# A change to a kernel

A Trainium2 kernel in raw Bass. Each change is traced through the code before it is run; then its result is given, and at the end why.

## The inputs

From the reference program:

~~~python
kernel_name = 'mk_cond_resid_d2_seqx_r2_552d44'
~~~

The reference program's inputs, by name, type and shape:

~~~text
x: float32 [4, 1024, 512]
itok_B_0_15: int32 [4]
itok_B_0_2: int32 [4]
L0_cond_fc1_w: float32 [2048, 512]
L0_cond_fc1_b: float32 [2048]
L0_cond_fc2_w: float32 [384, 2048]
L0_cond_fc2_b: float32 [384]
L0_cond_experts_w: float32 [16, 128, 2048]
L0_cond_experts_b: float32 [16, 128]
L1_cond_W1: float32 [512, 128]
L1_cond_b1: float32 [128]
L1_cond_v: float32 [128]
~~~

## The kernel

This version passes the check below. Parts that the changes do not touch are left out, as marked.

~~~python
import concourse.bass as bass
from concourse import mybir
from contextlib import ExitStack
NB, SEQ, D = 4, 1024, 512
HID, SHARED, PART = 2048, 384, 128
A = 128
P = 128
TT = 512
HC, DC, OC = HID // P, D // P, D // P
CH = SEQ // P
CT = TT // P
NEG = -1.0e30
GROUPS = 4
OUTS = 4
# ... lines 15 to 23 left out
PAIRS = HC // 2
KH = DC // 2
W = KH * P
A11, A12, S3, A22, S1, S2, S4 = range(7)
B11, B21, B22, T1, T2, T3, T4 = range(7)
BLOCKS = 7
P1, P5, P6, P3, P7, P2, P4 = range(7)
W_OF = {P1: A11, P5: S1, P6: S2, P3: S4, P7: S3, P2: A12, P4: A22}
X_OF = {P1: B11, P5: T1, P6: T2, P3: B22, P7: T3, P2: B21, P4: T4}
X_USER = {x: p for p, x in X_OF.items()}
# ... lines 34 to 44 stand in the diff
PLAIN_W = [A11, A21, A12, A22]
UNITS = 2 * HC
# ... lines 47 to 49 left out
POST_P = {(0, 2): [("ysum", oc) for oc in range(OC)], (1, 0): [("x1", oc) for oc in range(OC)], (1, 1): [("attn",)],
          (1, 2): [("xn", 0), ("xn", 1)], (2, 0): [("score",), ("xn", 2)], (2, 1): [("xn", 3), ("stats",)],
          (2, 2): [("bc", 0)], (3, 0): [("bc", 1), ("expE",), ("expPW", 0)], (3, 1): [("sums",), ("sums1",)],
          (4, 0): [("expPW", 1)], (4, 1): [("den", 0, CH), ("pool", 0)], (4, 2): [("pool", 1)],
          (5, 0): [("pool", 2), ("pool", 3)], (5, 1): [("pool", 4)], (5, 2): [("pool", 5)], (6, 0): [("pool", 6)],
# ... lines 55 to 65 stand in the diff
              ("den", 0, BC)] + [("pool", c) for c in range(BC)] + [("den", BC, CH)] + [("pool", c) for c in range(BC, CH)]
def body(kind):
    rows, job = {}, 0
    def numbered(tasks):
        nonlocal job
        out = []
        for task in tasks:
            out.append((task, job))
            job += task[0] in BANK
        return out
    if kind == "tail":
        rows["p", 0, 0] = numbered(TAIL_ORDER)
        return rows, job
    for p in range(PAIRS):
        for k in range(3):
            own = (POST_P if kind == "loop" else FIRST_P).get((p, k), [])
# ... lines 82 to 88 stand in the diff
TAIL, _ = body("tail")
BODIES = {"first": FIRST, "loop": LOOP, "tail": TAIL}
JB, JB_TAIL = 2, 4
assert J % JB == 0 and (J0 + (NB - 1) * J) % JB == 0
def job_of(kind, b, pos):
    return pos if kind == "first" else b * J + (J0 - J + pos)
def bank_of(kind, pos):
    return pos % JB_TAIL if kind == "tail" else (pos if kind == "first" else J0 + pos) % JB
# ... lines 97 to 101 left out
    return next(pos for (where, _, _), tasks in BODIES[kind].items() for k, pos in tasks if where == place and k == task)
# ... lines 103 to 107 left out
def build(nc, x, tok_e, tok_t, fc1_w, fc2_w, exp_w, exp_b, W1, biases, out):
# ... lines 109 to 111 left out
    with ctx:
# ... lines 113 to 120 left out
        def sem(name):
            return ctx.enter_context(nc.semaphore(name))
        w1s = nc.dram_tensor("w1s", (PAIRS, P, BLOCKS, 2, W), f32, kind="Internal").ap()
# ... lines 124 to 126 left out
        w1c = sb("w1c", [P, BLOCKS, 2, W], f32r)
# ... lines 128 to 165 left out
        xr = [xra[:, 0, :], xra[:, 1, :], xrb[:, 0, :], xrb[:, 1, :]]
        exr = exth[:, 0, :]
        xnhf, xnlf = over("xnh", "stageh", CH), over("xnl", "stagel", CH)
        w1raw = [xnhf[:, 4 + 2 * i:6 + 2 * i, :].rearrange("p a (j n) -> p (a j) n", j=2) for i in range(2)]
# ... lines 170 to 173 left out
        xhead = [hst[:, 8 + i, :] for i in range(4)]
# ... lines 175 to 181 left out
        xr_in, xhead_in = [sem(f"xr_in{i}") for i in range(4)], [sem(f"xhead_in{i}") for i in range(4)]
        xres_in = [sem(f"xres_in{i}") for i in range(OC)]
        w1raw_in, w2raw_in = [sem(f"w1raw_in{i}") for i in range(2)], [sem(f"w2raw_in{i}") for i in range(4)]
        w1_in, w1_out = [sem(f"w1_in{g}") for g in range(4)], [sem(f"w1_out{g}") for g in range(4)]
        w2_in, w2_out = [sem(f"w2_in{i}") for i in range(W2R)], [sem(f"w2_out{i}") for i in range(W2R)]
        ex_in, ex_out = sem("ex_in"), [sem(f"ex_out{i}") for i in range(2)]
        bias_in, expb_in, W1_in, type_in = sem("bias_in"), sem("expb_in"), sem("W1_in"), sem("type_in")
        out_put = [sem(f"out_put{i}") for i in range(OUTS)]
        const_done, mask_done = sem("const_done"), sem("mask_done")
        gstep = sem("gstep")
        vz_done = sem("vz_done")
        job_done = sem("job_done")
        bank_read = [sem(f"bank_read{i}") for i in range(JB_TAIL)]
        fc1_done, fc2_done = sem("fc1_done"), sem("fc2_done")
        snap_done, add_done, gelu_done = sem("snap_done"), sem("add_done"), sem("gelu_done")
        hshi, hslo = sem("hshi"), sem("hslo")
        w1hi, w1lo, w2hi, w2lo = sem("w1hi"), sem("w1lo"), sem("w2hi"), sem("w2lo")
        exhi, exlo = sem("exhi"), sem("exlo")
# ... lines 200 to 206 stand in the diff
        passed = sem("passed")
        Ehi, Elo = sem("Ehi"), sem("Elo")
        PWhi, Plo, Wlo = sem("PWhi"), sem("Plo"), sem("Wlo")
        sumhi = sem("sumhi")
        rd_done, row_sum, xfull_done = sem("rd_done"), sem("row_sum"), sem("xfull_done")
        NCHAIN, DIAG = 10, 3
        def wait(eng, s, value):
            if not (isinstance(value, int) and value <= 0):
                eng.wait_ge(s, value)
        def wait_used(eng, kind, b, pos):
            eng.wait_ge(bank_read[bank_of(kind, pos)], bank_turn(kind, b, pos) + 1)
        def gate(eng, s, value):
            wait(eng, s, value)
            eng.sem_inc(passed, 1)
# ... lines 221 to 227 left out
        def products(b, p, i):
            return b * (PAIRS * 7) + (p * 7 + i + 1)
        def steps(b, p, per, more):
            return b * (PAIRS * per) + (p * per + more)
# ... lines 232 to 238 stand in the diff
            return b * NX + (i + 1)
        def x_ready(kind, x_, k):
            return HEAD_SPLITS.index((x_, k)) if kind == "first" else k * BLOCKS + X_SPLITS.index(x_)
# ... lines 242 to 245 left out
        def _(sp):
            def x_rows(b, d, t):
                return batch_of(x, b)[:, d * P:(d + 1) * P, t * TT:(t + 1) * TT].rearrange("o p n -> (o p) n")
            def load_x(b, k, j):
                i, t = X_BLOCK_ROWS[j]
                sp.dma_start(xr[j], x_rows((b + 1) % NB, i * KH + k, t)).then_inc(xr_in[j], 16)
            def load_residual(b, t, oc):
                sp.dma_start(x1T[:, oc, :], x_rows(b, oc, t)).then_inc(xres_in[oc], 16)
            def load_w1(b, p, g):
                lo_, hi_, i = W_GROUPS[g]
                gate(sp, fc1_done, products(b, p, i))
                sp.dma_start(w1c[:, lo_:hi_, :, :].bitcast(f32), w1s[(p + 1) % PAIRS][:, lo_:hi_, :, :]).then_inc(w1_in[g], 16)
# ... lines 258 to 262 left out
            def load_w1raw(p):
                lo_ = 2 * p % HC
                sp.dma_start(w1raw[p % 2].rearrange("p (a j) n -> p a j n", a=2),
                             fc1_w[:, lo_:lo_ + 2, :].rearrange("p a (j n) -> p a j n", j=2)).then_inc(w1raw_in[p % 2], 16)
            def load_w2raw(n, e):
                sp.dma_start(w2raw[n % 4][:, 0:SHARED], fc2_w[:, n, :]).then_inc(w2raw_in[n % 4], 16)
                sp.dma_start(w2raw[n % 4][:, SHARED:D], batch_of(exp_w, e)[:, :, n, :].rearrange("o p n -> (o p) n")
                             ).then_inc(w2raw_in[n % 4], 16)
# ... lines 271 to 277 stand in the diff
                sp.dma_start(w2s[n], w2c[:, slot, :, 0:SHARED].bitcast(f32)).then_inc(w2_out[slot], 16)
                sp.dma_start(exs[0, n], w2c[:, slot, :, SHARED:D].bitcast(f32)).then_inc(w2_out[slot], 16)
            def load_ex(b, k, e):
                gate(sp, exlo, b * 4 + k)
                sp.dma_start(exr.rearrange("p (c n) -> p c n", c=4),
                             batch_of(exp_w, e)[:, :, 4 * k:4 * k + 4, :].rearrange("o p c n -> (o p) c n")
                             ).then_inc(ex_in, 16)
            def put_ex(b, k):
                gate(sp, exlo, b * 4 + (k + 1))
                tiles = slice(4 * (k % 2), 4 * (k % 2) + 4)
                for i, part_ in enumerate((Ph, Pl)):
                    sp.dma_start(batch_of(exs, b + 1)[:, 4 * k:4 * k + 4, :, i, :].rearrange("o c p n -> p (o c) n"),
                                 part_[:, tiles, :].bitcast(f32)).then_inc(ex_out[k % 2], 16)
            def put_rows(kind, b, tasks):
                for task, pos in tasks:
# ... lines 293 to 295 left out
                    rows = last_rows[:, c, :] if kind == "tail" else oo[:, c % OUTS, :]
                    if kind == "tail":
                        sp.wait_ge(bank_read[bank_of(kind, pos)], bank_turn(kind, b, pos) + 1)
                    else:
                        gate(sp, row_sum, b * CH + (c + 1 - CH))
                    sp.dma_start(batch_of(out, b - 1)[:, c * P:(c + 1) * P, :].rearrange("o p n -> (o p) n"), rows
                                 ).then_inc(out_put[c % OUTS], 16)
            def expert_of(b):
                return sp.value_load(batch_of(tok_e, b).rearrange("(o n) -> o n", o=1), min_val=0, max_val=exp_w.shape[0] - 1)
            def first_step(p, e, e1):
# ... lines 306 to 377 stand in the diff
                            load_residual(b, 1, oc)
                    if u == 14:
                        for i in range(2):
                            gate(sp, ex_out[i], b * 64 + 64)
                    gate(sp, fc2_done, units(b, n, OC, OC))
                    if kind == "first" and n + 4 - HC < HC:
                        sp.wait_ge(w2_out[n % W2R], 32 * ((n + 4 - HC) // W2R + 1))
                    load_w2(b + (n + 4) // UNITS, (n + 4) % UNITS)
            def part(kind, b):
# ... lines 387 to 392 left out
                e1 = expert_of((b + 1) % NB)
                for p in range(PAIRS):
                    if kind == "first":
                        first_step(p, e, e1)
                    else:
                        loop_step(b, p, e1)
                second_half(kind, b)
            def load_x_head(j, k):
# ... lines 401 to 411 stand in the diff
            run(sp, part)
            for i in range(OUTS):
                sp.wait_ge(out_put[i], 16 * NB * CH // OUTS)
            for i in range(4):
                sp.wait_ge(xr_in[i], 16 * (2 * NB + 1))
                sp.wait_ge(w1_in[i], 16 * ((NB - 1) * PAIRS + 1))
            for i in range(2):
                sp.wait_ge(ex_out[i], 64 * NB)
# ... lines 420 to 422 left out
        def _(pool):
# ... lines 424 to 433 left out
            def sum_w1(p):
                raw = w1raw[p % 2]
                pool.wait_ge(w1raw_in[p % 2], 16 * (p // 2 + 1))
                wait(pool, w1lo, 4 * p - 2 if p > 1 else 0)
                nc.gpsimd.tensor_tensor(wS[:, 0, :], raw[:, 2, :], raw[:, 3, :], ALU.add).then_inc(w1sum, 1)
                pool.wait_ge(w1sum, 4 * p + 1 - 4)
                nc.gpsimd.tensor_tensor(wS[:, 1, :], wS[:, 0, :], raw[:, 0, :], ALU.subtract).then_inc(w1sum, 1)
                pool.wait_ge(w1sum, 4 * p + 2 - 4)
# ... lines 442 to 489 stand in the diff
                e = pool.value_load(tok_e[b:b + 1].rearrange("(o n) -> o n", o=1), min_val=0, max_val=exp_b.shape[0] - 1)
                pool.dma_start(bcol[:, R_EXP + b:R_EXP + b + 1], batch_of(exp_b, e).rearrange("o p -> p o")).then_inc(expb_in, 16)
# ... lines 492 to 505 left out
            for gr in range(GROUPS):
                rows = slice(32 * gr, 32 * gr + 32)
# ... lines 508 to 523 left out
            before_masks, per_mask = counted[0], 10
            for p in range(4, PAIRS + 1):
# ... lines 526 to 533 stand in the diff
                    made[0] += 1
                    ins.then_inc(gstep, 1)
                    gate(pool, gstep, b * per_mask + (before_masks - per_mask + made[0]))
                gate(pool, type_in, b * 16)
# ... lines 538 to 540 left out
                then(nc.gpsimd.tensor_tensor(tyf[:, 3:4], tyf[:, 1:2], tyf[:, 2:3], ALU.add))
# ... lines 542 to 547 left out
                nc.gpsimd.tensor_tensor(TM[:, :], TM[:, :], K0[:, :], ALU.add).then_inc(mask_done, 1)
                if kind == "tail":
                    pool.wait_ge(hslo, units(NB - 1, HC + CH))
                    for c in range(CH):
                        if c >= CT:
                            wait_used(pool, kind, b, at(kind, "p", ("xn", c % CT)))
                        nc.gpsimd.tensor_tensor(xfull[:, c, :], xnh[:, c, :].bitcast(f32), xnl[:, c, :].bitcast(f32),
                                                ALU.add).then_inc(xfull_done, 1)
                    return
                for p in range(PAIRS):
                    for k in range(3):
                        for task, pos in LOOP["p", p, k]:
                            if task[0] == "pool":
                                c = task[1]
# ... lines 562 to 569 stand in the diff
            def three(ps, ah, al, bh, bl, first, last, onto=False):
                nc.tensor.matmul(ps, ah, bh, start=first, stop=False, skip_group_check=onto)
                nc.tensor.matmul(ps, ah, bl, start=False, stop=False, skip_group_check=onto)
                return nc.tensor.matmul(ps, al, bh, start=False, stop=last, skip_group_check=onto)
            def product(kind, b, p, i):
                bank, w, x_, g = hA if i in IN_A else hF, W_OF[i], X_OF[i], GROUP_OF[i]
                if kind == "first":
                    pe.wait_ge(w1lo, 4 * p + g + 1)
                else:
                    pe.wait_ge(w1_in[g], b * (16 * PAIRS) + 16 * (p + 1 - PAIRS))
                if i == P1:
                    wait(pe, gelu_done, steps(b, p, 4, 0))
                elif i == P5:
                    wait(pe, add_done, stage(b, p, 0))
# ... lines 584 to 587 left out
                for k in range(KH):
                    if p == (kind == "first"):
                        pe.wait_ge(xlo, splits_of_x(b, x_ready(kind, x_, k)))
                    cols = slice(k * P, (k + 1) * P)
                    last = three(bank[:, :], w1c[:, w, 0, cols], w1c[:, w, 1, cols], xch[:, x_, k, :], xcl[:, x_, k, :],
                                 k == 0 and i in (P1, P5, P2), k == KH - 1, i not in (P1, P5, P2))
                last.then_inc(fc1_done, 1)
            def plain_pair():
                for i, (w, x_, m) in enumerate(PLAIN):
                    pe.wait_ge(w1lo, PLAIN_W.index(w) + 1)
                    for k in range(KH):
# ... lines 599 to 604 left out
                        last = three(hp[m][:, :], w1c[:, w, 0, cols], w1c[:, w, 1, cols], xh, xl, i < 4 and k == 0, i >= 4 and k == KH - 1)
# ... lines 606 to 623 left out
            def job(kind, b, place, task, pos):
# ... lines 625 to 629 left out
                if task[0] == "xn":
# ... lines 631 to 634 left out
                    for i in range(OC):
                        last = nc.tensor.transpose(bank[:, i * P:(i + 1) * P], x1T[:, i, c * P:(c + 1) * P], ident[:, :])
                elif task[0] == "attn":
                    if kind == "first":
                        pe.wait_ge(W1lo, 1)
                    for dc in range(DC):
                        pe.wait_ge(x1lo, T * OC + (dc + 1))
                        last = three(bank[:, :], W1h[:, dc, :], W1l[:, dc, :], x1h[t][:, dc, :], x1l[t][:, dc, :],
                                     dc == 0, dc == DC - 1)
                elif task[0] == "score":
# ... lines 645 to 647 left out
                    for i in range(CT):
                        last = nc.tensor.matmul(bank[0:CH, 0:P], vz[:, t * CT + i, :], th[t][:, i * P:(i + 1) * P],
# ... lines 650 to 662 left out
                elif task[0] == "sums":
                    pe.wait_ge(Elo, b)
                    wait_used(pe, kind, b, at(kind, place, ("xn", CT - 1)))
                    for c in range(CH):
                        nc.tensor.matmul(bank[:, :], E4[:, c, :], xnh[:, c, :], start=(c == 0), stop=False)
                        last = nc.tensor.matmul(bank[:, :], E4[:, c, :], xnl[:, c, :], start=False, stop=(c == CH - 1))
                elif task[0] == "sums1":
                    last = nc.tensor.matmul(bank[:, 0:2], E1[:, :, :].rearrange("p g c -> p (g c)"), ones2[:, :],
                                            start=True, stop=True)
                elif task[0] == "den":
# ... lines 673 to 676 left out
                    for c in range(c0, c1):
# ... lines 678 to 680 left out
                        last = nc.tensor.matmul(two, Ws[:, c, :], B1s[:, :], start=False, stop=True)
                elif task[0] == "pool":
                    c = task[1]
                    three(bank[:, :], Ph[:, c, :], Pl[:, c, :], xnh[:, c, :], xnl[:, c, :], True, False)
                    last = nc.tensor.matmul(bank[:, :], Ws[:, c, :], Bs[:, :], start=False, stop=True)
# ... lines 686 to 729 left out
        def _(act):
            def hi(out_, in_):
                return nc.scalar.activation(out_, in_, ACT.Copy)
            def split_w1(p, g):
                lo_, hi_, i = W_GROUPS[g]
                raw = wS[:, 0:3, :] if g == 1 else w1raw[p % 2][:, lo_:hi_, :]
                if g in (0, 2):
                    act.wait_ge(w1raw_in[p % 2], 16 * (p // 2 + 1))
                else:
                    act.wait_ge(w1sum, 4 * p + (3 if g == 1 else 4) - 4)
                if p > 1:
                    act.wait_ge(fc1_done, products(0, p - 1, i))
                    act.wait_ge(w1_out[g], 16 * (p - 1))
                elif g != 1:
# ... lines 744 to 750 stand in the diff
                act.wait_ge(w2raw_in[n % 4], 32 * (n // 4 + 1))
                if n >= W2R:
                    act.wait_ge(fc2_done, units(0, n - W2R, OC, OC))
                    act.wait_ge(w2_out[slot], 32 * (n // W2R))
                hi(w2c[:, slot, 0, :], w2raw[n % 4]).then_inc(w2hi, 1)
            def snap(kind, b, p, i):
                bank, to, order = {P1: (hA, gb[:, 0, :], 1), P5: (hF, hst[:, 2 * p + 1, :], 2), P6: (hA, hst[:, 2 * p, :], 3)}[i]
# ... lines 758 to 764 left out
                elif p >= 4 and p < 6:
                    act.wait_ge(xlo, NX)
                act.wait_ge(fc1_done, products(b, p, i))
                hi(to, bank[:, :]).then_inc(snap_done, 1)
            def gelu(b, p, order):
                m = 2 * p + (order in (2, 4))
                tile = {1: hst[:, 2 * p, :], 2: hst[:, 2 * p + 1, :], 3: gb[:, 0, :], 4: gb[:, 1, :]}[order]
                if order < 4:
                    act.wait_ge(add_done, stage(b, p, order))
                else:
                    act.wait_ge(fc1_done, products(b, p, P4))
                    wait(act, hslo, units(b, 2 * p, 1, 0))
                nc.scalar.activation(tile, hA[:, :] if order == 4 else tile, ACT.Gelu, bias=bcol[:, R_FC1 + m:R_FC1 + m + 1]
                                     ).then_inc(gelu_done, 1)
            def gelu_plain(m):
                tile, done = [(gb[:, 0, :], 4), (gb[:, 1, :], 5), (hst[:, 0, :], 6), (hst[:, 1, :], 7)][m]
# ... lines 781 to 791 stand in the diff
                before, m = hs_before(b, n)
                wait(act, fc2_done, units(before, m, OC, OC))
                hi(hs[:, n % HSR, 0, :], tile).then_inc(hshi, 1)
            def task_part(kind, b, place, task, pos):
# ... lines 796 to 799 left out
                if task[0] == "xc":
                    k, x_ = task[1] // BLOCKS, X_SPLITS[task[1] % BLOCKS]
# ... lines 802 to 808 stand in the diff
                    k = task[1]
                    act.wait_ge(ex_in, b * 64 + 16 * (k + 1))
                    if k == 0:
                        act.wait_ge(xlo, splits_of_x(b, NX - 1))
                    wait(act, ex_out[k % 2], b * 64 + 32 * (k // 2))
                    hi(Ph[:, 4 * (k % 2):4 * (k % 2) + 4, :].rearrange("p c n -> p (c n)"), exr).then_inc(exhi, 1)
                elif task[0] == "W1":
                    act.wait_ge(W1_in, 16)
                    hi(W1h[:, :, :].rearrange("p c a -> p (c a)"), W1raw).then_inc(W1hi, 1)
                elif task[0] == "x1":
                    oc = task[1]
                    act.wait_ge(ysum, T * OC + (oc + 1))
# ... lines 821 to 824 left out
                    hi(x1h[t][:, oc, :], x1T[:, oc, :]).then_inc(x1hi, 1)
# ... lines 826 to 835 left out
                elif task[0] == "expPW":
# ... lines 837 to 841 left out
                    act.wait_ge(ex_out[h], b * 64 if kind == "tail" else b * 64 + 64)
# ... lines 843 to 846 left out
                elif task[0] == "sums":
                    hi(Bs[:, :], bank[:, :]).then_inc(sumhi, 1)
                elif task[0] == "sums1":
                    hi(B1s[:, :], bank[:, 0:2]).then_inc(sumhi, 1)
            def step(kind, b, p):
                def tasks(k):
# ... lines 853 to 869 stand in the diff
                gelu(b, p, 1)
                gelu(b, p, 2)
                if kind == "first":
                    split_w2(2 * p + 1)
                tasks(1)
                gelu(b, p, 3)
                split_h(b, 2 * p)
# ... lines 877 to 882 left out
            def part(kind, b):
# ... lines 884 to 887 left out
                for p in range(PAIRS):
                    step(kind, b, p)
                for u in range(HC):
                    split_h(b, HC + u)
                    for task, pos in BODIES[kind]["u", u, 0]:
                        task_part(kind, b, "u", task, pos)
            def split_head(x_, k):
                src, landed = (xr, xr_in) if k == 0 else (xhead, xhead_in)
# ... lines 896 to 902 stand in the diff
                act.wait_ge(landed[1], 16)
                hi(b12h[:, k, :], src[1]).then_inc(b12hi, 1)
            split_plain(A11)
            split_head(B11, 0)
            split_head(B11, 1)
            split_plain(A21)
# ... lines 909 to 911 left out
            split_head(B21, 0)
            split_head(B21, 1)
            split_plain(A22)
            split_head(B22, 0)
# ... lines 916 to 936 stand in the diff
            def lo(out_, in_, hi_):
                return nc.vector.tensor_tensor(out_, in_, hi_.bitcast(f32), ALU.subtract)
            def task_part(kind, b, place, task, pos):
                t, T = half_of(place, b)
                bk = bank_of(kind, pos)
# ... lines 942 to 948 stand in the diff
                elif task[0] == "ex":
                    k = task[1]
                    dve.wait_ge(exhi, b * 4 + (k + 1))
                    tiles = slice(4 * (k % 2), 4 * (k % 2) + 4)
                    lo(Pl[:, tiles, :].rearrange("p c n -> p (c n)"), exr, Ph[:, tiles, :].rearrange("p c n -> p (c n)")
                       ).then_inc(exlo, 1)
                elif task[0] == "W1":
# ... lines 956 to 963 left out
                elif task[0] == "ysum":
                    oc = task[1]
# ... lines 966 to 973 left out
                elif task[0] == "x1":
                    oc = task[1]
# ... lines 976 to 1006 left out
                elif task[0] == "expE":
# ... lines 1008 to 1010 left out
                    for gr in range(GROUPS - 1):
                        last = nc.vector.tensor_copy(diagonal[:, 32 * gr:32 * gr + (CH - 1) * (P + 1) + 1:P + 1], Ef[:, :])
# ... lines 1013 to 1039 left out
                elif task[0] == "pool":
                    c = task[1]
                    if c >= OUTS and kind != "tail":
                        dve.wait_ge(out_put[c % OUTS], b * (16 * CH // OUTS) + 16 * (c // OUTS - CH // OUTS))
                    if c == 0 or kind == "tail" and c == BC:
                        dve.wait_ge(rd_done, b + c // BC)
                    if kind == "tail":
                        dve.wait_ge(xfull_done, c + 1)
                        nc.vector.scalar_tensor_tensor(last_rows[:, c, :], bank[:, :], rd[:, c:c + 1], xfull[:, c, :],
                                                       ALU.mult, ALU.add).then_inc(used, 1)
# ... lines 1050 to 1055 stand in the diff
            def maxima(b):
                nc.vector.tensor_tensor_scan(G8[:, P - 1::-1], s8[:, P - 1::-1], s8[:, P - 1::-1], NEG, ALU.max, ALU.max
# ... lines 1058 to 1060 left out
            def row_maxima(b):
                nc.vector.tensor_tensor(Ef[:, :], st[:, 0:CH], st[:, CH:2 * CH], ALU.subtract).then_inc(chain, 1)
# ... lines 1063 to 1070 left out
            def split_w1(p, g):
                lo_, hi_, _ = W_GROUPS[g]
                raw = wS[:, 0:3, :] if g == 1 else w1raw[p % 2][:, lo_:hi_, :]
                dve.wait_ge(w1hi, 4 * p + g + 1)
                lo(w1c[:, lo_:hi_, 1, :], raw, w1c[:, lo_:hi_, 0, :]).then_inc(w1lo, 1)
            def split_w2(n):
                slot = n % W2R
                dve.wait_ge(w2hi, n + 1)
                lo(w2c[:, slot, 1, :], w2raw[n % 4], w2c[:, slot, 0, :]).then_inc(w2lo, 1)
            def add(b, p, order):
                tile, bank, i = {1: (hst[:, 2 * p, :], hF, P3), 2: (hst[:, 2 * p + 1, :], hA, P7), 3: (gb[:, 0, :], hF, P2)}[order]
                dve.wait_ge(fc1_done, products(b, p, i))
                dve.wait_ge(snap_done, stage(b, p, 3))
                nc.vector.tensor_tensor(tile, bank[:, :], tile, ALU.add).then_inc(add_done, 1)
            def split_h(b, n):
                s = n % HC
                tile = gb[:, s % 2, :] if n < HC else hst[:, s, :]
                dve.wait_ge(hshi, units(b, n, 1, 1))
                lo(hs[:, n % HSR, 1, :], tile, hs[:, n % HSR, 0, :]).then_inc(hslo, 1)
            def step(kind, b, p):
                def tasks(k):
# ... lines 1092 to 1110 stand in the diff
                add(b, p, 3)
                split_h(b, 2 * p)
                split_h(b, 2 * p + 1)
                if kind == "first":
                    split_w1(p + 1, 2)
                    split_w1(p + 1, 3)
                tasks(2)
# ... lines 1118 to 1128 left out
            def split_plain(w):
                dve.wait_ge(w1hi, PLAIN_W.index(w) + 1)
                lo(w1c[:, w, 1, :], w1raw[0][:, w, :], w1c[:, w, 0, :]).then_inc(w1lo, 1)
            def split_head(x_, k):
                src = xr if k == 0 else xhead
                dve.wait_ge(xhi, HEAD_SPLITS.index((x_, k)) + 1)
                lo(xcl[:, x_, k, :], src[X_TILE[x_]], xch[:, x_, k, :]).then_inc(xlo, 1)
# ... lines 1136 to 1178 stand in the diff
    import concourse.bacc as bacc
    from concourse.bass_utils import run_bass_kernel_spmd
    by = {name: np.asarray(a) for name, a in inputs.items()}
    columns = lambda a: a.reshape(-1, P).T
    fc1_w = by["L0_cond_fc1_w"].reshape(HC, P, DC, P).transpose(3, 0, 2, 1).reshape(P, HC, D)
# ... lines 1184 to 1201 left out
~~~

## The check

Each version is built for the chip and then run in the instruction-level simulator with its race detector on. The run must end, and the outputs must be finite and agree with the reference within bounds. A version can fail by a data race, a semaphore race, a deadlock, NaN or inf, wrong values, a read of memory that it has not written, or a refusal by the build. The simulator fills memory that was never written with NaN and refuses most reads of bytes that still belong to an earlier tile.

## Change 1, to the kernel above

~~~diff
--- before.py
+++ after.py
@@ -34,11 +34,11 @@
 IN_A = (P1, P6, P7, P4)
 W_GROUPS = [(0, 1, P1), (4, 7, P3), (1, 2, P2), (2, 4, P4)]
 GROUP_OF = {P1: 0, P5: 1, P6: 1, P3: 1, P7: 3, P2: 2, P4: 3}
-X_SPLITS = [B11, B21, B22, T1, T3, T2, T4]
+X_SPLITS = [B11, T1, B22, T3, T2, B21, T4]
 X_TILE = {B11: 0, B21: 2, B22: 3, T1: 0, T3: 1, T2: 3, T4: 2}
 X_BLOCK_ROWS = [(0, 0), (0, 1), (1, 0), (1, 1)]
 HEAD_SPLITS = [(x, k) for x in (B11, B21, B22, T1, T2, T3, T4) for k in range(KH)]
-HEAD_SUMS = [T1, T3, T2, T4]
+X_SUMS = [T1, T3, T2, T4]
 NX = BLOCKS * KH
 A21, B12 = S3, T1
 PLAIN = [(A11, B11, 0), (A21, B11, 1), (A11, B12, 2), (A21, B12, 3), (A12, B21, 0), (A22, B21, 1), (A12, B22, 2), (A22, B22, 3)]
@@ -55,11 +55,13 @@
           (6, 1): [("pool", 7)]}
 POST_U = {1: [("ysum", oc) for oc in range(OC)], 2: [("x1", 0)], 3: [("x1", 1)], 4: [("x1", 2)], 5: [("x1", 3)],
           6: [("attn",)], 7: [("xn", 0)], 8: [("xn", 1)], 9: [("xn", 2)], 10: [("xn", 3)], 11: [("score",)]}
-PREP_U = {0: [0, 1], 2: [2], 3: [3], 4: [4], 5: [5], 6: [6], 8: [7], 9: [8, 9], 10: [10], 11: [11], 12: [12], 13: [13]}
+PREP_U = {0: [("xc", 0), ("xs", 0)], 2: [("xc", 1), ("xs", 1)], 3: [("xc", 2)], 4: [("xc", 3), ("xs", 2)],
+          5: [("xc", 4), ("xc", 5)], 6: [("xs", 3)], 7: [("xc", 6)], 8: [("xc", 7), ("xs", 4)], 9: [("xc", 8), ("xs", 5)],
+          10: [("xc", 9)], 11: [("xc", 10), ("xs", 6)], 12: [("xc", 11), ("xc", 12)], 13: [("xs", 7)], 14: [("xc", 13)]}
 EX_P = [(0, 0), (0, 1), (1, 1), (1, 2)]
 EX_FIRST = [(2, 1), (3, 1), (4, 1), (5, 1)]
-FIRST_P = {(2, 0): [("W1",)]}
-X_LOADS = {5: (1, 4), 6: (0, 5), 7: (2, 6), 8: (3, 6)}
+FIRST_P = {(6, 0): [("W1",)]}
+X_LOADS = {5: ((0, 1), 3, 2), 7: ((3,), 4, 3), 8: ((2,), 6, 3)}
 TAIL_ORDER = [("ysum", 0), ("x1", 0), ("ysum", 1), ("x1", 1), ("ysum", 2), ("x1", 2), ("ysum", 3), ("x1", 3),
               ("attn",), ("xn", 0), ("score",), ("xn", 1), ("stats",),
               ("expE",), ("xn", 2), ("xn", 3), ("bc", 0), ("bc", 1), ("sums",), ("sums1",), ("expPW", 0), ("expPW", 1),
@@ -82,7 +84,7 @@
             ex = EX_P if kind == "loop" else EX_FIRST
             rows["p", p, k] = numbered([("ex", i) for i, place in enumerate(ex) if place == (p, k)] + own)
     for u in range(HC):
-        rows["u", u, 0] = numbered(POST_U.get(u, []) + [("xc", i) for i in PREP_U.get(u, [])])
+        rows["u", u, 0] = numbered(POST_U.get(u, []) + PREP_U.get(u, []))
     return rows, job
 FIRST, J0 = body("first")
 LOOP, J = body("loop")
@@ -200,7 +202,7 @@
         w1sum = sem("w1sum")
         W1hi, W1lo = sem("W1hi"), sem("W1lo")
         xsum, hsum, xhi, xlo, xnhi = sem("xsum"), sem("hsum"), sem("xhi"), sem("xlo"), sem("xnhi")
-        b12hi, b12lo = sem("b12hi"), sem("b12lo")
+        b12hi, b12lo, plain_in = sem("b12hi"), sem("b12lo"), sem("plain_in")
         ysum, x1hi, x1lo = sem("ysum"), sem("x1hi"), sem("x1lo")
         chain = sem("chain")
         exp_done = sem("exp_done")
@@ -232,7 +234,7 @@
         def stage(b, p, more):
             return b * (PAIRS * 3) + (p * 3 + more - 3)
         def sums_of_x(b, i):
-            return b * 8 + (4 + i + 1)
+            return b * 8 + (i + 1)
         def units(b, n, per=1, more=0):
             return b * (UNITS * per) + (n * per + more)
         def splits_of_x(b, i):
@@ -271,7 +273,8 @@
             def put_w1(p, g):
                 lo_, hi_, _ = W_GROUPS[g]
                 sp.wait_ge(w1lo, 4 * p + g + 1)
-                sp.dma_start(w1s[p % PAIRS][:, lo_:hi_, :, :], w1c[:, lo_:hi_, :, :].bitcast(f32)).then_inc(w1_out[g], 16)
+                sp.dma_start(w1s[p % PAIRS][:, lo_:hi_, :, :], w1c[:, lo_:hi_, :, :].bitcast(f32)
+                             ).then_inc(w1_out[g] if p < PAIRS else w1_in[g], 16)
             def put_w2(n):
                 slot = n % W2R
                 sp.wait_ge(w2lo, n + 1)
@@ -306,72 +309,84 @@
                 if p + 2 <= PAIRS:
                     sp.wait_ge(w1lo, 4 * p + 4)
                     load_w1raw(p + 2)
+                if p == 1:
+                    load_ex(0, 0, e1)
+                if p == PAIRS - 1:
+                    for i in range(2):
+                        sp.wait_ge(ex_out[i], 64)
+                    load_x(0, 0, 0)
+                    load_x(0, 0, 1)
                 put_w1(p + 1, 0)
                 if p == 0:
+                    for g in (1, 2, 3):
+                        put_w1(1, g)
                     sp.wait_ge(fc1_done, products(0, 0, P4))
                     sp.dma_start(W1raw, W1).then_inc(W1_in, 16)
                 for n in (2 * p, 2 * p + 1):
                     put_w2(n)
                     if n + 4 < HC:
                         load_w2raw(n + 4, e)
-                    if n % 2 == 0:
+                    if n % 2 == 0 and p > 0:
                         put_w1(p + 1, 1)
-                        if (p, 1) in EX_FIRST:
-                            load_ex(0, EX_FIRST.index((p, 1)), e1)
                 if (p, 1) in EX_FIRST:
-                    put_ex(0, EX_FIRST.index((p, 1)))
-                if p == 4:
+                    k = EX_FIRST.index((p, 1))
+                    put_ex(0, k)
+                    if k < 3:
+                        load_ex(0, k + 1, e1)
+                if p == 5:
                     for oc in range(OC):
                         load_residual(0, 0, oc)
-                if p == 6:
-                    for i in range(2):
-                        sp.wait_ge(ex_out[i], 64)
-                    for j in (0, 1, 3, 2):
-                        load_x(0, 0, j)
                 if p == PAIRS - 1:
+                    load_x(0, 0, 3)
+                    load_x(0, 0, 2)
                     for n in (12, 13):
                         sp.wait_ge(fc2_done, units(0, n, OC, OC))
                         sp.wait_ge(w2_out[n % W2R], 32 * (n // W2R + 1))
                         load_w2(0, n + 4)
-                put_w1(p + 1, 2)
-                put_w1(p + 1, 3)
-                if p == PAIRS - 1:
-                    for g in range(4):
-                        sp.wait_ge(w1_out[g], 16 * PAIRS)
-                        load_w1(0, p, g)
+                if p > 0:
+                    put_w1(p + 1, 2)
+                    put_w1(p + 1, 3)
             def loop_step(b, p, e1):
+                if p == 0:
+                    load_ex(b, 0, e1)
                 load_w1(b, p, 0)
                 if p == PAIRS - 1:
-                    for j in (0, 1, 3, 2):
-                        load_x(b, 0, j)
+                    for oc in range(OC):
+                        gate(sp, out_put[oc], b * (16 * CH // OUTS))
+                        load_residual(b, 0, oc)
                 for k in range(3):
-                    if (p, k) in EX_P:
-                        load_ex(b, EX_P.index((p, k)), e1)
                     put_rows("loop", b, LOOP["p", p, k])
                     if k == 0:
                         load_w1(b, p, 1)
                         gate(sp, fc2_done, units(b, 2 * p - 2, OC, OC))
                         load_w2(b, 2 * p + 2)
+                        if p == PAIRS - 1:
+                            load_x(b, 0, 0)
+                            load_x(b, 0, 1)
                     elif k == 1:
                         load_w1(b, p, 2)
                         load_w1(b, p, 3)
                         gate(sp, fc2_done, units(b, 2 * p - 1, OC, OC))
                         load_w2(b, 2 * p + 3)
+                        if p == PAIRS - 1:
+                            load_x(b, 0, 3)
+                            load_x(b, 0, 2)
                     if (p, k) in EX_P:
-                        put_ex(b, EX_P.index((p, k)))
+                        i = EX_P.index((p, k))
+                        put_ex(b, i)
+                        if i < 3:
+                            load_ex(b, i + 1, e1)
                 if p == PAIRS - 2:
                     gate(sp, job_done, job_of("loop", b, at("loop", "p", ("pool", CH - 1))) + 1)
-                if p == PAIRS - 1:
-                    for oc in range(OC):
-                        gate(sp, out_put[oc], b * (16 * CH // OUTS))
-                        load_residual(b, 0, oc)
             def second_half(kind, b):
                 for u in range(HC):
                     n = 14 + u
                     if u in X_LOADS:
-                        j, last = X_LOADS[u]
-                        gate(sp, xlo, splits_of_x(b + 1, last))
-                        load_x(b, 1, j)
+                        tiles, split, total = X_LOADS[u]
+                        gate(sp, xlo, splits_of_x(b + 1, split))
+                        gate(sp, xsum, sums_of_x(b, total))
+                        for j in tiles:
+                            load_x(b, 1, j)
                     if u == 12:
                         gate(sp, job_done, job_of(kind, b, at(kind, "u", ("xn", CT - 1))) + 1)
                         for oc in range(OC):
@@ -401,11 +416,18 @@
                 i, t = X_BLOCK_ROWS[j]
                 to, done = (xr, xr_in) if k == 0 else (xhead, xhead_in)
                 sp.dma_start(to[j], x_rows(0, i * KH + k, t)).then_inc(done[j], 16)
-            load_w1raw(0)
-            for j in range(4):
+            def load_plain(m):
+                sp.dma_start(w1raw[0][:, m:m + 3:2, :], fc1_w[:, 0:2, m * W:(m + 1) * W]).then_inc(w1raw_in[0] if m else plain_in, 16)
+            load_plain(0)
+            for j in (0, 1):
                 load_x_head(j, 0)
                 load_x_head(j, 1)
+            load_plain(1)
+            load_x_head(2, 0)
+            load_x_head(2, 1)
             load_w1raw(1)
+            load_x_head(3, 0)
+            load_x_head(3, 1)
             e = expert_of(0)
             for n in range(4):
                 load_w2raw(n, e)
@@ -442,48 +464,12 @@
                 nc.gpsimd.tensor_tensor(wS[:, 2, :], raw[:, 1, :], wS[:, 1, :], ALU.subtract).then_inc(w1sum, 1)
                 pool.wait_ge(w1sum, 4 * p + 3 - 4)
                 nc.gpsimd.tensor_tensor(raw[:, 2, :], raw[:, 0, :], raw[:, 2, :], ALU.subtract).then_inc(w1sum, 1)
-            def sum_x(b, k):
-                def seen(x_):
-                    gate(pool, xlo, splits_of_x(b + 1, k * BLOCKS + X_SPLITS.index(x_)))
-                def summed(i):
-                    gate(pool, xsum, sums_of_x(b, 4 * k + i - 1))
-                def landed(j):
-                    gate(pool, xr_in[j], b * 32 + (32 + 16 * k))
-                landed(0)
-                landed(1)
-                seen(B11)
-                nc.gpsimd.tensor_tensor(xr[0], xr[1], xr[0], ALU.subtract).then_inc(xsum, 1)
-                landed(3)
-                summed(1)
-                nc.gpsimd.tensor_tensor(xr[1], xr[3], xr[1], ALU.subtract).then_inc(xsum, 1)
-                seen(B22)
-                summed(2)
-                nc.gpsimd.tensor_tensor(xr[3], xr[3], xr[0], ALU.subtract).then_inc(xsum, 1)
-                landed(2)
-                seen(B21)
-                summed(3)
-                nc.gpsimd.tensor_tensor(xr[2], xr[2], xr[3], ALU.subtract).then_inc(xsum, 1)
-            def sum_head():
-                for j in (0, 1):
-                    pool.wait_ge(xhead_in[j], 16)
-                pool.wait_ge(xlo, HEAD_SPLITS.index((B11, 1)) + 1)
-                nc.gpsimd.tensor_tensor(xhead[0], xhead[1], xhead[0], ALU.subtract).then_inc(xsum, 1)
-                pool.wait_ge(xhead_in[3], 16)
-                pool.wait_ge(b12lo, 2)
-                pool.wait_ge(xsum, 1)
-                nc.gpsimd.tensor_tensor(xhead[1], xhead[3], xhead[1], ALU.subtract).then_inc(xsum, 1)
-                pool.wait_ge(xlo, HEAD_SPLITS.index((B22, 1)) + 1)
-                pool.wait_ge(xsum, 2)
-                nc.gpsimd.tensor_tensor(xhead[3], xhead[3], xhead[0], ALU.subtract).then_inc(xsum, 1)
-                pool.wait_ge(xsum, 3)
-                nc.gpsimd.tensor_tensor(xhead[2], xhead[2], xhead[3], ALU.subtract).then_inc(xsum, 1)
             pool.dma_start(bcol[:, 0:NFIX], biases).then_inc(bias_in, 16)
             link(nc.gpsimd.memset(ident[:, :], 0.0))
             mark(ident[:, :], -1, P, 1, equal=True, fill=1.0).then_inc(const_done, 1)
             link(nc.gpsimd.memset(ones8[:, :], 1.0))
             link(nc.gpsimd.memset(ones2[:, :].bitcast(f32), 1.0))
             link(nc.gpsimd.memset(vz[:, :, :], 0.0))
-            sum_head()
             sum_w1(1)
             pool.wait_ge(const_done, 1)
             for b in range(NB):
@@ -526,8 +512,6 @@
                 sum_w1(p)
             def part(kind, b):
                 if kind == "first":
-                    for k in range(KH):
-                        sum_x(b, k)
                     return
                 made = [0]
                 def then(ins):
@@ -562,8 +546,6 @@
                                 wait_used(pool, kind, b, pos)
                                 nc.gpsimd.tensor_tensor(oo[:, c % OUTS, :], oo[:, c % OUTS, :], xnl[:, c, :].bitcast(f32),
                                                         ALU.add).then_inc(row_sum, 1)
-                for k in range(KH):
-                    sum_x(b, k)
             run(pool, part)
         @block.tensor
         def _(pe):
@@ -744,7 +726,7 @@
                     act.wait_ge(fc1_done, {0: 2, 2: 6, 3: 7}[g])
                 hi(w1c[:, lo_:hi_, 0, :], raw).then_inc(w1hi, 1)
             def split_plain(w):
-                act.wait_ge(w1raw_in[0], 16)
+                act.wait_ge(plain_in if w in (A11, A21) else w1raw_in[0], 16)
                 hi(w1c[:, w, 0, :], w1raw[0][:, w, :]).then_inc(w1hi, 1)
             def split_w2(n):
                 slot = n % W2R
@@ -781,11 +763,11 @@
                 act.wait_ge(fc1_done, done)
                 nc.scalar.activation(tile, hp[m][:, :], ACT.Gelu, bias=bcol[:, R_FC1 + m % 2:R_FC1 + m % 2 + 1]
                                      ).then_inc(gelu_done, 1)
-            def split_h(b, n):
+            def split_h(b, n, order=None):
                 s = n % HC
                 if n < HC:
                     tile = gb[:, s % 2, :]
-                    act.wait_ge(gelu_done, steps(b, s // 2, 4, 3 + s % 2))
+                    act.wait_ge(gelu_done, steps(b, s // 2, 4, order or 3 + s % 2))
                 else:
                     tile = hst[:, s, :]
                     act.wait_ge(gelu_done, steps(b, s // 2, 4, 1 + s % 2))
@@ -802,7 +784,7 @@
                     if x_ in (B11, B21, B22):
                         act.wait_ge(xr_in[X_TILE[x_]], b * 32 + (32 + 16 * k))
                     else:
-                        act.wait_ge(xsum, sums_of_x(b, 4 * k + HEAD_SUMS.index(x_)))
+                        act.wait_ge(xsum, sums_of_x(b, 4 * k + X_SUMS.index(x_)))
                     act.wait_ge(fc1_done, products(b, PAIRS - 1, X_USER[x_]))
                     hi(xch[:, x_, k, :], xr[X_TILE[x_]]).then_inc(xhi, 1)
                 elif task[0] == "ex":
@@ -853,17 +835,26 @@
                     for task, pos in BODIES[kind]["p", p, k]:
                         task_part(kind, b, "p", task, pos)
                 if kind == "first" and p == 0:
-                    split_w2(0)
-                    split_h(b, 0)
-                    split_h(b, 1)
-                    split_w2(1)
                     return
+                early = kind == "first" and p == 1
                 snap(kind, b, p, P1)
                 snap(kind, b, p, P5)
-                if kind == "first":
+                if early:
+                    split_head(T3, 0)
+                    split_head(T3, 1)
+                    split_w1(1, 2)
+                    split_w1(1, 3)
+                elif kind == "first":
                     split_w1(p + 1, 0)
                     split_w2(2 * p)
                 snap(kind, b, p, P6)
+                if early:
+                    split_head(T4, 0)
+                    split_head(T4, 1)
+                    split_h(b, 1)
+                    split_w2(1)
+                    split_w1(p + 1, 0)
+                    split_w2(2 * p)
                 tasks(0)
                 if kind == "first":
                     split_w1(p + 1, 1)
@@ -896,7 +887,7 @@
                 if x_ in (B11, B21, B22):
                     act.wait_ge(landed[X_TILE[x_]], 16)
                 else:
-                    act.wait_ge(hsum if k == 0 else xsum, HEAD_SUMS.index(x_) + 1)
+                    act.wait_ge(hsum, X_SUMS.index(x_) * KH + k + 1)
                 hi(xch[:, x_, k, :], src[X_TILE[x_]]).then_inc(xhi, 1)
             def split_b12(k):
                 src, landed = (xr, xr_in) if k == 0 else (xhead, xhead_in)
@@ -916,21 +907,17 @@
             split_head(B22, 1)
             split_head(T1, 0)
             split_head(T1, 1)
+            split_w1(1, 0)
+            split_w1(1, 1)
             act.wait_ge(bias_in, 16)
-            split_w1(1, 0)
+            gelu_plain(0)
+            split_w2(0)
             split_head(T2, 0)
             split_head(T2, 1)
-            gelu_plain(0)
             gelu_plain(1)
-            split_w1(1, 1)
+            split_h(0, 0, 1)
             gelu_plain(2)
             gelu_plain(3)
-            split_head(T3, 0)
-            split_head(T3, 1)
-            split_w1(1, 2)
-            split_w1(1, 3)
-            split_head(T4, 0)
-            split_head(T4, 1)
             run(act, part)
         @block.vector
         def _(dve):
@@ -942,7 +929,9 @@
                 bank, used = jb[bk], bank_read[bk]
                 if task[0] in ("score", "stats", "bc", "den", "pool"):
                     dve.wait_ge(job_done, job_of(kind, b, pos) + 1)
-                if task[0] == "xc":
+                if task[0] == "xs":
+                    sum_of_x(b, task[1] // 4, X_SUMS[task[1] % 4])
+                elif task[0] == "xc":
                     k, x_ = task[1] // BLOCKS, X_SPLITS[task[1] % BLOCKS]
                     dve.wait_ge(xhi, splits_of_x(b + 1, task[1]))
                     lo(xcl[:, x_, k, :], xr[X_TILE[x_]], xch[:, x_, k, :]).then_inc(xlo, 1)
@@ -1050,6 +1039,15 @@
                         return
                     nc.vector.scalar_tensor_tensor(oo[:, c % OUTS, :], bank[:, :], rd[:, c:c + 1], xnh[:, c, :].bitcast(f32),
                                                    ALU.mult, ALU.add).then_inc(used, 1)
+            def sum_of_x(b, k, x_):
+                to, a, c = {T1: (0, 1, 0), T3: (1, 3, 1), T2: (3, 3, 0), T4: (2, 2, 3)}[x_]
+                split_before = {T1: B11, T2: B22, T4: B21}.get(x_)
+                if x_ in (T1, T3):
+                    dve.wait_ge(xr_in[a], b * 32 + (32 + 16 * k))
+                if split_before is not None:
+                    dve.wait_ge(xlo, splits_of_x(b + 1, k * BLOCKS + X_SPLITS.index(split_before)))
+                wait(dve, xsum, sums_of_x(b, 4 * k + X_SUMS.index(x_) - 1))
+                nc.vector.tensor_tensor(xr[to], xr[a], xr[c], ALU.subtract).then_inc(xsum, 1)
             def link(ins, b, number):
                 ins.then_inc(chain, 1)
                 dve.wait_ge(chain, b * NCHAIN + (number - NCHAIN))
@@ -1092,19 +1090,26 @@
                     for task, pos in BODIES[kind]["p", p, k]:
                         task_part(kind, b, "p", task, pos)
                 if kind == "first" and p == 0:
-                    split_w2(0)
-                    split_h(b, 0)
+                    return
+                if kind == "first" and p == 1:
+                    add(b, p, 1)
+                    split_head(T4, 0)
+                    split_head(T4, 1)
+                    add(b, p, 2)
                     split_h(b, 1)
                     split_w2(1)
-                    return
-                if kind == "first":
                     split_w1(p + 1, 0)
                     split_w2(2 * p)
-                tasks(0)
-                if kind == "first":
                     split_w1(p + 1, 1)
-                add(b, p, 1)
-                add(b, p, 2)
+                else:
+                    if kind == "first":
+                        split_w1(p + 1, 0)
+                        split_w2(2 * p)
+                    tasks(0)
+                    add(b, p, 1)
+                    if kind == "first":
+                        split_w1(p + 1, 1)
+                    add(b, p, 2)
                 if kind == "first":
                     split_w2(2 * p + 1)
                 tasks(1)
@@ -1136,43 +1141,50 @@
             def split_b12(k):
                 dve.wait_ge(b12hi, k + 1)
                 lo(b12l[:, k, :], (xr if k == 0 else xhead)[1], b12h[:, k, :]).then_inc(b12lo, 1)
-            def sum_head(x_):
-                to, a, b = {T1: (0, 1, 0), T3: (1, 3, 1), T2: (3, 3, 0), T4: (2, 2, 3)}[x_]
+            def sum_head(x_, k):
+                src = xr if k == 0 else xhead
+                to, a, c = {T1: (0, 1, 0), T3: (1, 3, 1), T2: (3, 3, 0), T4: (2, 2, 3)}[x_]
                 split_before = {T1: B11, T2: B22, T4: B21}.get(x_)
+                if x_ in (T1, T3):
+                    dve.wait_ge((xr_in if k == 0 else xhead_in)[a], 16)
                 if split_before is None:
-                    dve.wait_ge(b12lo, 1)
+                    dve.wait_ge(b12lo, k + 1)
                 else:
-                    dve.wait_ge(xlo, HEAD_SPLITS.index((split_before, 0)) + 1)
-                wait(dve, hsum, HEAD_SUMS.index(x_))
-                nc.vector.tensor_tensor(xr[to], xr[a], xr[b], ALU.subtract).then_inc(hsum, 1)
+                    dve.wait_ge(xlo, HEAD_SPLITS.index((split_before, k)) + 1)
+                wait(dve, hsum, X_SUMS.index(x_) * KH + k)
+                nc.vector.tensor_tensor(src[to], src[a], src[c], ALU.subtract).then_inc(hsum, 1)
             split_plain(A11)
             split_head(B11, 0)
             split_head(B11, 1)
             split_plain(A21)
             split_b12(0)
             split_b12(1)
-            sum_head(T1)
+            sum_head(T1, 0)
+            sum_head(T1, 1)
             split_plain(A12)
             split_head(B21, 0)
             split_head(B21, 1)
             split_plain(A22)
             split_head(B22, 0)
             split_head(B22, 1)
-            sum_head(T3)
-            sum_head(T2)
             split_head(T1, 0)
             split_head(T1, 1)
-            sum_head(T4)
             split_w1(1, 0)
+            split_w1(1, 1)
+            sum_head(T3, 0)
+            sum_head(T3, 1)
+            sum_head(T2, 0)
+            sum_head(T2, 1)
+            split_w2(0)
             split_head(T2, 0)
             split_head(T2, 1)
-            split_w1(1, 1)
+            split_h(0, 0)
             split_head(T3, 0)
             split_head(T3, 1)
             split_w1(1, 2)
             split_w1(1, 3)
-            split_head(T4, 0)
-            split_head(T4, 1)
+            sum_head(T4, 0)
+            sum_head(T4, 1)
             run(dve, part)
 def kernel(**inputs):
     import numpy as np
~~~

### Trace

1. Inventory, in diff order.
- Constants: `X_SPLITS` is reordered, and `HEAD_SUMS` becomes `X_SUMS`. `PREP_U` now carries `xc` and `xs` tasks. `FIRST_P` moves `W1` from (2,0) to (6,0). `X_LOADS` gets tile tuples and two gates.
- Semaphores: `plain_in` is new, and `sums_of_x` loses its base of 4. `put_w1(8,g)` increments `w1_in` instead of `w1_out`.
- SP: ex, x, residual and w1 transfers move. The reload of pair 0 goes. `load_plain` splits the first weight load.
- Pool: `sum_x` and `sum_head` go, and DVE takes both.
- ACT and DVE: the head splits, `split_h` and `split_w2` are reordered, with special code at first p=1.

2. Sums on DVE, k=0. `X_SPLITS` indices are B11 0, T1 1, B22 2, T3 3, T2 4, B21 5, T4 6.
- u0 splits B11, then T1 does `xr[0]=xr[1]-xr[0]`. It waits for xr_in[1] and for B11's xlo. The B11 split itself needed xr_in[0].
- u2 splits T1, then T3 does `xr[1]=xr[3]-xr[1]` after xr_in[3] and xsum b*8+1.
- u3 splits B22. u4 splits T3, then T2 does `xr[3]=xr[3]-xr[0]` after B22's xlo and xsum +2.
- u5 splits T2 and B21. u6 does T4, `xr[2]-xr[3]`, after B21's xlo and xsum +3. u7 splits T4.
- Every `lo` waits for xhi, so xlo covers ACT's read too. Overwriting a tile that ACT still reads is excluded.

3. Counts. Body b makes eight sums, so b=0 gives 1..8 and b=3 gives 25..32. ACT waits `b * 8 + (i + 1)` with i=4k+index. The first wait of b=0 is 0 and is skipped. The head uses `hsum` only, so `xsum` really starts at 0.

4. Are tiles reloaded too early at k=1?
- SP u5 loads tiles 0 and 1 after xlo index 3 (T3 split) and xsum +3 (T2 sum, the last reader of xr[0]).
- u7 loads tile 3 after the T2 split and sum T4. u8 loads tile 2 after the T4 split.
- All readers are covered. Consumers come at u8 (xr0, xr1), u9 (xr3) and u12 (xr2), each waiting for b*32+48.
- Each producer sits at an earlier u than its SP gate. By u8 SP has already issued W2 up to unit 25, which is u9 on ACT and DVE, so no cycle forms.
- Total per xr_in: 16 for the head plus 8*16 is 144, equal to 16*(2*4+1).

5. `load_plain(m)`: the slice `m:m+3:2` gives blocks 0,2 or 1,3. The source is two rows of column half m. Block a*2+j holds row a, half j, so the shapes and contents match. A11=0 and A21=2 wait for `plain_in`; A12=1 and A22=3 wait for w1raw_in[0]>=16. The load of w1raw(2) brings w1raw_in[0] to 32, which is what p=2 waits for.

6. Head order. hsum goes T1 1,2; T3 3,4; T2 5,6; T4 7,8. ACT waits index*2+k+1, which agrees. xhi and xlo both follow B11, B21, B22, T1, T2, T3, T4 as in `HEAD_SPLITS`. T3's sum overwrites B12 only after `b12lo` k+1. T2 waits for B22's xlo, and T4 for B21's.

7. Does first p=1 deadlock?
- ACT needs P1 and P5 before the T3 split. PE's P1 needs w1lo 5 and gelu_done 4. P5 needs w1lo 6 and T1. All are produced beforehand.
- P6 needs T2, which is split before `run`. ACT's `split_w1(1,3)` waits for w1sum 4 and fc1_done 7, which precede P1.
- DVE then does T3, w1(1,2), w1(1,3) and sum T4. P7 needs w1lo 8 and T3's xlo 12, both given without P7.
- DVE adds P3, splits T4, adds P7, and then does `split_h(b,1)` and `split_w2(1)`. A PE unit 1 issued before P7 would hang.
- PE's unit placement and the first waits of `snap` are in left-out lines. The loop gates for 2p-2 and 2p-1 are consistent with late placement.

8. `split_h(0,0,1)` waits for gelu_done 1, the write of gb0 by `gelu_plain(0)`. Unit 1 keeps gelu_done 4. The hshi order 0,1 and w2hi order 0,1,2 are the same on ACT and DVE. DVE skips `tasks(0)` at p=1, and first (1,0) is empty in both tables.

9. Removed wait `w1_out[g] >= 16*PAIRS` and the reload.
- w1c already holds pair 8, which is pair 0. Loop b=1, p=0 waits for w1_in 128-112=16, supplied by `put_w1(8,g)`, which itself waited for w1lo.
- The next load into w1c is gated on fc1_done of a product that waited for that put, so the put's read is over.
- Are w1s[1..7] landed before the loop reads them? ACT's `split_w1(8,g)` waits for w1_out 16*7=112, which is all seven puts. That closes the DRAM hazard.
- w1_in ends at 16*(24+1), equal to the final wait.

10. SP first_step. At p=0, put(1,1..3) waits for w1lo 8, which needs nothing later from SP: w1raw(1) and w2raw 0..3 were issued earlier. `split_w1(2,g)` needs w1_out 16, now issued at p=0. `load_ex(0,0)` moves to p=1, after the P4 wait of p=0. Later `load_ex(k+1)` follows `put_ex(k)` and gates exlo k+1, so exr is free. ex_in stays one transfer at a time.

11. Loop `load_ex(b,0)` now precedes the P1 gate. If th[0] shares exth[:,0], its reader is the score at u11. SP has just passed u=15, which gates unit 29 (u15 on PE) on fc2_done. The Trainium skill's TensorE page says matmuls complete in program order, so the score is done.

12. The loop residual at p=7 moves ahead of k=0 but keeps its gate `out_put[oc] >= b*32`. Those puts were issued by p=6, so it is neither early nor stuck. x loads only move later, behind the pool gate at p=6. In first, the ex_out 64 wait still precedes them.

13. W1 is read at (6,0), later than before. W1raw's placement is in left-out lines, as are DVE's waits beside it. The printed consumer is attn at u6, with `pe.wait_ge(W1lo, 1)`, so it is not read before it is written.

14. Operands: the new DVE subtractions read fp32 SBUF tiles over full partitions, which is legal. `xs` carries no bank job, so numbering should hold; ACT's printed branches ignore it.

15. Weighing. No printed line yields a fault. The riskiest access is the loop's read of w1s and w1c without the old wait, closed by `act.wait_ge(w1_out[g], 16 * (p - 1))` and the w1_in increment. Remaining risk lies in W1raw's alias and PE's unit order. The forecast is a pass.

Verdict before the run: it passes the check (chance of passing: 77 in 100).

### Result

The version passed the check. It also gave the right result on a Trainium2 chip.

## Why change 1 passed

A near version deadlocked:

~~~text
DeadlockException: Deadlock detected!
simulate(): machine quiescent with 13 timeline(s) still parked — deadlock:
  Core 0: ACT waits for an instruction of its own.
  The program has branches, so an instruction said to be still to come may never run.
  Core 0: ACT is stuck at I-4234 (Activation, kernel.py:714): gelu_done (Sem158) is 2 and must be >= 3. ACT I-4236 (Activation, kernel.py:764) would add 1, but comes 1 instruction after this wait, on the same engine; 61 more instructions would add to it.
[cut]
~~~

From that version to this one:

~~~diff
--- before.py
+++ after.py
@@ -764,9 +764,9 @@
                 nc.scalar.activation(tile, hp[m][:, :], ACT.Gelu, bias=bcol[:, R_FC1 + m % 2:R_FC1 + m % 2 + 1]
                                      ).then_inc(gelu_done, 1)
-            def split_h(b, n):
+            def split_h(b, n, order=None):
                 s = n % HC
                 if n < HC:
                     tile = gb[:, s % 2, :]
-                    act.wait_ge(gelu_done, steps(b, s // 2, 4, 3 + s % 2))
+                    act.wait_ge(gelu_done, steps(b, s // 2, 4, order or 3 + s % 2))
                 else:
                     tile = hst[:, s, :]
@@ -916,5 +916,5 @@
             split_head(T2, 1)
             gelu_plain(1)
-            split_h(0, 0)
+            split_h(0, 0, 1)
             gelu_plain(2)
             gelu_plain(3)
~~~

The version could most easily have broken at the early split of unit 0 on ACT. `split_h(0, 0)` used to run after all four plain gelus. This change puts it between `gelu_plain(1)` and `gelu_plain(2)`, where `gelu_done` can be only 2.

With the default, the wait is `steps(0, 0, 4, 3)` = 3. Only ACT's next gelu can supply that third increment, and it sits behind the wait on ACT's own in-order stream. The near version's message shows this: `gelu_done` is 2 and must be >= 3, and I-4236 on the same engine would add 1. I-4234 is likely the `hi` of that split and I-4236 `gelu_plain(2)`.

`split_h(0, 0, 1)` selects the wait `steps(0, 0, 4, 1)` = 1. That value is also sufficient. `gelu_plain(0)` writes `gb[:, 0, :]` and makes the first increment, and unit 0 reads exactly that tile. All other calls leave `order` at None and keep their old waits, `3 + s % 2` for `n < HC` and `1 + s % 2` for the rest. DVE's `split_h` waits on `hshi`, so it follows. In the kernel before the change, the split ran after the gelus, so 3 was already reached.

The deciding rule comes from the code and the message: a wait must not need an increment that stands later on its own engine. The chip run gave the right result. The near version on a chip is not run.

The trace in hindsight. The forecast was right. Step 8 decided it: `split_h(0,0,1)` waits for the increment of `gelu_plain(0)`, the writer of `gb[:, 0, :]`. It did not spell out that the default value 3 would hang there, since only two gelus precede the split.



Steps 7 and 11 partly rested on left-out PE order, step 13 on the left-out place of W1raw. The result settles the doubt of step 7 about a hang at first p=1. It shows no fault from W1raw in the simulator or in the chip run. Step 15 named the w1s and w1c reads as riskiest; the lines it quoted do close them, but the near failure lay in step 8.

To carry over. When a split is moved between the producers it used to follow, recount its semaphore threshold at the new place: it must be reachable without an increment that stands later on its own engine, and still cover the writer of the tile it reads.
